# A change to a kernel

A Trainium2 kernel in raw Bass. Each change is traced through the code before it is run; then its result is given, and at the end why.

## The inputs

The reference program's inputs, by name, type and shape:

~~~text
x: float32 [4, 1024, 1024]
fside_BxSxS_0: float32 [4, 1024, 1024]
cond_512: float32 [4, 256]
L0_cond_w: float32 [1024]
L0_cond_u: float32 [1024]
L0_ffn_workspace: float32 [16, 1024]
L0_ffn_compete_w: float32 [16, 1024]
L0_ffn_compete_b: float32 [16]
L0_ffn_write_w: float32 [1024, 1024]
L0_ffn_write_b: float32 [1024]
L0_ffn_in_proj_w: float32 [3072, 1024]
L0_ffn_in_proj_b: float32 [3072]
L0_ffn_out_proj_w: float32 [1024, 1024]
L0_ffn_out_proj_b: float32 [1024]
L0_ffn_ig_w: float32 [1, 1024]
L0_ffn_ig_b: float32 [1]
L0_ffn_norm_pre_w: float32 [1024]
L0_ffn_norm_post_w: float32 [1024]
~~~

## The kernel

This version passes the check below. Parts that the changes do not touch are left out, as marked.

~~~python
import concourse.bass as bass
from concourse import mybir
from contextlib import ExitStack
fp32 = mybir.dt.float32
bf16 = mybir.dt.bfloat16
ALU = mybir.AluOpType
ACT = mybir.ActivationFunctionType
AXX = mybir.AxisListType.X
P = 128
B, T, C = 4, 1024, 1024
TD = 256
S, K = 16, 4
H = C // 64
NC = C // P
NT = B * NC
BS = B * S
HS = H * S
HP = H // 2
Q = 4
TQ = T // Q
EXP_CAP = 10686474581524.463
ER_CAP = 2.0 ** 62
BIG = 3.0e38
SCALE = 0.125
def wait(eng, sem, count):
    if not (isinstance(count, int) and count <= 0):
        eng.wait_ge(sem, count)
def exists(n):
    return not isinstance(n, int) or 0 <= n < NT
def over_tiles(eng, body, lag):
    fill = 4
    for n in range(fill):
        body(n, n % 2)
    with eng.Fori(fill // 2, NT // 2 - 1) as j:
        for p in range(2):
            body(j * 2 + p, p)
    for n in range(NT - 2, NT + lag):
        body(n, n % 2)
def build(nc, xT, kT, x, cond, w_cols, u_cols, work_t, cw_cols, npre_cols, cb_col, wr_T, wr_b, wq, wk_T,
          wv_T, bq_cols, bk_cols, bv_cols, wo_T, wo_b, npost, out):
    with ExitStack() as ctx:
        def sb(name, shape, dt=fp32):
            return ctx.enter_context(nc.sbuf_tensor(name, shape, dt))
        def sem(name):
            return ctx.enter_context(nc.semaphore(name))
        x0T_d = nc.dram_tensor("x0T_scratch", [NT, P, T], fp32).ap()
        x1T_d = nc.dram_tensor("x1T_scratch", [NT, P, C], fp32).ap()
        A_d = nc.dram_tensor("A_scratch", [B, HP, P, NC * 32], fp32).ap()
        Bm_d = nc.dram_tensor("B_scratch", [B, 2, P, C], fp32).ap()
        sb_d = nc.dram_tensor("score_bias_scratch", [B, HP, 32], fp32).ap()
        xres = sb("xres", [P, NT, NC, P])
        ident = sb("ident", [P, P])
        cwz = sb("cwz", [P, NC, 32])
        cws = sb("cws", [P, 2, 32])
        sumsq_w = sb("sumsq_w", [P, 32])
        fold = sb("fold", [P, S])
        rows = sb("rows", [P, P])
        ones_row, head0_row = rows[0:1, :], [rows[64:65, :], rows[96:97, :]]
        tiny = sb("tiny", [P, 4])
        decay = sb("decay", [P, B, NC])
        gain = sb("gain", [P, B, NC])
        ucol = sb("ucol", [P, NT])
        wcol = sb("wcol", [P, NT])
        small = sb("small", [P, 32])
        cbcol = sb("cbcol", [BS, 1])
        bqc = sb("bqc", [P, HP])
        bkc = sb("bkc", [P, HP])
        bvc = sb("bvc", [P, HP])
        nprec = sb("nprec", [P, NC])
        top8 = sb("top8", [BS, 24])
        hstat = sb("hstat", [P, 4])
        work = sb("work", [P, 18944])
        def cut(at, n):
            return work[:, at:at + n]
        banks = [ctx.enter_context(nc.psum_tensor(f"bank{i}", [P, 2 * 512], fp32)) for i in range(4)]
# ... lines 76 to 83 left out
        def csem(name):
            cond_sems.append(cond_ctx.enter_context(nc.semaphore(name)))
            return cond_sems[-1]
# ... lines 87 to 90 left out
        def constants_sp(sp):
            sp.dma_start(kbuf[0], kT[0, :, :]).then_inc(k_in[0], 16)
            sp.dma_start(condb.rearrange("p (b d) -> p b d", b=B),
                         cond.rearrange("(o b) d -> o b d", o=1).broadcast_to([P, B, TD])).then_inc(cin, 16)
            for dst, src in ((wcol[:], w_cols), (ucol[:], u_cols), (cwraw, cw_cols), (nprec[:], npre_cols),
                             (cbcol[:], cb_col), (bqc[:], bq_cols), (bkc[:], bk_cols), (bvc[:], bv_cols)):
# ... lines 97 to 110 left out
        def constants_dve(dve):
            n = [0]
            def step(ins):
                n[0] += 1
                ins.then_inc(c_dve, 1)
                dve.wait_ge(c_dve, n[0])
# ... lines 117 to 125 left out
            dve.wait_ge(cin, 9 * 16)
            step(nc.vector.tensor_reduce(small[:, 0:4], condb.rearrange("p (b d) -> p b d", b=B), AXX, ALU.add))
            step(nc.vector.tensor_tensor(cwz[:, :, 0:S], cwraw.rearrange("p (c s) -> p c s", c=NC),
                                         nprec[:].rearrange("p (c o) -> p c o", o=1).broadcast_to([P, NC, S]),
                                         ALU.mult))
            dve.wait_ge(c_act, 3)
            step(nc.vector.tensor_scalar(small[:, 8:12], small[:, 4:8], 1.0, None, ALU.add))
            step(nc.vector.reciprocal(small[:, 12:16], small[:, 8:12]))
            step(nc.vector.tensor_scalar(small[:, 16:20], small[:, 12:16], 0.5, 0.5, ALU.mult, ALU.add))
            step(nc.vector.tensor_scalar(small[:, 20:24], small[:, 12:16], 0.2, 0.8, ALU.mult, ALU.add))
            half = small[:, 16:20].rearrange("p (b o) -> p b o", o=1).broadcast_to([P, B, NC])
            g4 = small[:, 20:24].rearrange("p (b o) -> p b o", o=1).broadcast_to([P, B, NC])
            step(nc.vector.tensor_tensor(decay[:], wcol[:].rearrange("p (b c) -> p b c", b=B), half, ALU.mult))
            step(nc.vector.tensor_copy(gain[:], g4))
            step(nc.vector.memset(head0_row[1], 0.0))
            step(nc.vector.memset(head0_row[1].rearrange("o (b r) -> o b r", b=B)[:, :, 0:S], 1.0))
        def constants_act(act):
            act.wait_ge(cin, 9 * 16)
            nc.scalar.activation(wcol[:], wcol[:], ACT.Exp).then_inc(c_act, 1)
            act.wait_ge(c_act, 1)
            nc.scalar.activation(wcol[:], wcol[:], ACT.Exp, scale=-1.0).then_inc(c_act, 1)
            act.wait_ge(c_dve, 10)
            nc.scalar.activation(small[:, 4:8], small[:, 0:4], ACT.Exp, scale=-1.0).then_inc(c_act, 1)
# ... lines 149 to 159 left out
        lgacc = cut(17408, B * TQ).rearrange("p (b t) -> p b t", b=B)
        ps_num = banks[0:2]
        ps_nat = banks[2]
        ps_lg = banks[3]
        x0_out = csem("x0_out")
        ek_raw, eu_raw, er_raw = csem("ek_raw"), csem("eu_raw"), csem("er_raw")
# ... lines 166 to 172 left out
        with nc.Block() as block:
            @block.sync
            def _(sp):
                def body(n, p):
                    if exists(n + 1) and not (isinstance(n, int) and n == 0):
                        wait(sp, dv_used, n)
                        sp.dma_start(kbuf[1 - p], kT[n + 1, :, :]).then_inc(k_in[1 - p], 16)
                    if exists(n) and not (isinstance(n, int) and n == 0):
                        wait(sp, s_ok, n - 1)
                        sp.dma_start(rbuf[p], xT[n, :, :]).then_inc(r_in[p], 16)
                    if exists(n - 2):
                        wait(sp, x0_ok, n - 1)
                        sp.dma_start(x0T_d[n - 2, :, :], x0T).then_inc(x0_out, 16)
                constants_sp(sp)
                over_tiles(sp, body, 2)
                sp.wait_ge(x0_out, 16 * NT)
            @block.scalar
            def _(act):
                def exp_k(n, p):
                    wait(act, k_in[p], (n // 2 + 1) * 16)
                    wait(act, ek_ok, n)
                    nc.scalar.activation(ekr, kbuf[p], ACT.Exp).then_inc(ek_raw, 1)
                def exp_uk(n, p):
                    wait(act, delta_ok, n)
                    nc.scalar.activation(eur, kbuf[p], ACT.Exp, bias=ucol[:, bass.ds(n, 1)]).then_inc(eu_raw, 1)
                nc.scalar.preload_act_table_set("natural_log_exp_and_others")
                exp_k(0, 0)
                constants_act(act)
                exp_uk(0, 0)
                act.wait_ge(c_dve, 19)
                def body(n, p):
                    if exists(n - 1):
                        wait(act, er_ok, n)
                        nc.scalar.activation(rbuf[1 - p], rbuf[1 - p], ACT.Ln, bias=1.0).then_inc(l1_ok, 1)
                        wait(act, den_ok, n)
                        d = den[1 - p]
                        nc.scalar.activation(d, d, ACT.Relu, bias=tiny[:, 0:1]).then_inc(guard_ok, 1)
                        wait(act, guard_ok, n)
                        nc.scalar.activation(d, d, ACT.Ln, bias=tiny[:, 1:2]).then_inc(l2_ok, 1)
                    if exists(n):
                        wait(act, r_in[p], (n // 2 + 1) * 16)
                        nc.scalar.activation(rbuf[p], rbuf[p], ACT.Exp, scale=-1.0).then_inc(er_raw, 1)
                    if exists(n - 2):
                        wait(act, x0_ok, n - 1)
                        wait(act, lg_ok, n - 2)
                        nc.scalar.activation(sq, x0T, ACT.Square).then_inc(sq_ok, 1)
                        nc.scalar.activation(cws[:, p, :], cwz[:, (n - 2) % NC, :], ACT.Copy).then_inc(cws_ok, 1)
                    if exists(n + 1):
                        exp_k(n + 1, 1 - p)
                        exp_uk(n + 1, 1 - p)
                    if exists(n - 1):
                        wait(act, s_ok, n)
                        nc.scalar.activation(den[1 - p], den[1 - p], ACT.Exp, scale=-1.0).then_inc(y_ok, 1)
                    if exists(n - 2):
                        wait(act, lg_ok, n - 1)
                        nc.scalar.activation(lgacc[:, (n - 2) // NC, :], ps_lg[:, 0:TQ], ACT.Copy).then_inc(lg_add, 1)
                        wait(act, nat_ok, n - 1)
                        nc.scalar.activation(xres[:, n - 2, :, :].rearrange("p a c -> p (a c)"), ps_nat[:, :],
                                             ACT.Copy).then_inc(nat_ev, 1)
                over_tiles(act, body, 2)
            @block.vector
            def _(dve):
                constants_dve(dve)
                nc.vector.memset(lgacc, 0.0).then_inc(lg_zero, 1)
                def body(n, p):
                    if exists(n):
                        wait(dve, ek_raw, n + 1)
                        wait(dve, df_ok, n)
                        nc.vector.tensor_scalar(ek, ekr, EXP_CAP, None, ALU.min).then_inc(ek_ok, 1)
                    if exists(n - 1):
                        wait(dve, er_raw, n)
                        nc.vector.tensor_scalar(rbuf[1 - p], rbuf[1 - p], ER_CAP, None, ALU.min).then_inc(er_ok, 1)
                    if exists(n):
                        wait(dve, ek_ok, n + 1)
                        wait(dve, nb_ok, n)
                        nc.vector.tensor_tensor(ekv, ek, kbuf[p], ALU.mult).then_inc(ekv_ok, 1)
                        wait(dve, eu_raw, n + 1)
                        wait(dve, den_ok, n - 1)
                        nc.vector.scalar_tensor_tensor(delta[p], eur, EXP_CAP, ek, ALU.min, ALU.subtract)\
                            .then_inc(delta_ok, 1)
                    if exists(n - 2):
                        wait(dve, y_ok, n - 1)
                        wait(dve, num_ok, n - 1)
                        wait(dve, x0_out, (n - 2) * 16)
                        wait(dve, lg_ok, n - 2)
                        wait(dve, nat_ok, n - 2)
                        g = gain[:].rearrange("p b c -> p (b c)")[:, bass.ds(n - 2, 1)]
                        nc.vector.scalar_tensor_tensor(x0T, ps_num[p][:, :], g, den[p], ALU.mult, ALU.mult)\
                            .then_inc(x0_ok, 1)
                    if exists(n):
                        dec = decay[:].rearrange("p b c -> p (b c)")[:, bass.ds(n, 1)].broadcast_to([P, T])
                        wait(dve, sum1_ok, n)
                        nc.vector.tensor_tensor_scan(db[:, ::-1], dec, ek[:, ::-1], 0.0, ALU.mult, ALU.add)\
                            .then_inc(db_ok, 1)
                        wait(dve, x0_ok, n - 1)
                        nc.vector.tensor_tensor_scan(den[p], dec, ek, 0.0, ALU.mult, ALU.add).then_inc(df_ok, 1)
                        wait(dve, ekv_ok, n + 1)
                        wait(dve, num_ok, n)
                        nc.vector.tensor_tensor_scan(nf, dec, ekv, 0.0, ALU.mult, ALU.add).then_inc(nf_ok, 1)
                        nc.vector.tensor_tensor_scan(nb[:, ::-1], dec, ekv[:, ::-1], 0.0, ALU.mult, ALU.add)\
                            .then_inc(nb_ok, 1)
                over_tiles(dve, body, 3)
            @block.gpsimd
            def _(pool):
                constants_pool(pool)
                def body(n, p):
                    if exists(n):
                        wait(pool, delta_ok, n + 1)
                        nc.gpsimd.tensor_tensor(kbuf[p], delta[p], kbuf[p], ALU.mult).then_inc(dv_ok, 1)
                    if exists(n - 1):
                        wait(pool, l1_ok, n)
                        wait(pool, l2_ok, n)
                        nc.gpsimd.tensor_tensor(den[1 - p], den[1 - p], rbuf[1 - p], ALU.add).then_inc(s_ok, 1)
                    if exists(n):
                        wait(pool, df_ok, n + 1)
                        wait(pool, db_ok, n + 1)
                        nc.gpsimd.tensor_tensor(den[p], den[p], db, ALU.add).then_inc(sum1_ok, 1)
                        wait(pool, sum1_ok, n + 1)
                        nc.gpsimd.tensor_tensor(den[p], den[p], delta[p], ALU.add).then_inc(den_ok, 1)
                over_tiles(pool, body, 1)
            @block.tensor
            def _(pe):
                pe.wait_ge(c_id, 8)
                def body(n, p):
                    def numerator(v, have, used, k):
                        wait(pe, have, n + 1)
                        for h in range(2):
                            cols = slice(512 * h, 512 * h + 512)
                            last = nc.tensor.matmul(ps_num[p][:, cols], ident[:], v[:, cols], start=(k == 0),
                                                    stop=(k == 2), skip_group_check=True)
                        if used:
                            last.then_inc(used, 1)
                    if exists(n - 2):
                        wait(pe, x0_ok, n - 1)
                        wait(pe, nat_ev, n - 2)
                        for tc in range(NC):
                            last = nc.tensor.transpose(ps_nat[:, tc * P:(tc + 1) * P], x0T[:, tc * P:(tc + 1) * P],
                                                       ident[:])
                        last.then_inc(nat_ok, 1)
                    if exists(n):
                        numerator(kbuf[p], dv_ok, dv_used, 0)
                    if exists(n - 2):
                        wait(pe, sq_ok, n - 1)
                        wait(pe, cws_ok, n - 1)
                        if isinstance(n, int) and n == 2:
                            pe.wait_ge(lg_zero, 1)
                        wait(pe, lg_add, n - 2)
                        nc.tensor.matmul(ps_lg[:, 0:TQ], ident[:], lgacc[:, (n - 2) // NC, :], start=True,
                                         stop=False, skip_group_check=True)
                        for k, (w, v) in enumerate(((cws[:, p, :], x0T), (sumsq_w[:], sq))):
                            for q in range(Q):
                                last = nc.tensor.matmul(ps_lg[32 * q:32 * q + 32, 0:TQ], w,
                                                        v[:, q * TQ:(q + 1) * TQ], start=False, stop=(k == 1),
                                                        skip_group_check=True)
                        last.then_inc(lg_ok, 1)
                    if exists(n):
                        numerator(nf, nf_ok, None, 1)
                        numerator(nb, nb_ok, num_ok, 2)
                over_tiles(pe, body, 2)
        CH = C // 2
# ... lines 333 to 344 left out
        Bmat = [cut(at, 2048).rearrange("p (i x) -> p i x", i=2) for at in (14336, 0)]
        sbias = sb("sbias", [P, 2, HS])
        bias_in = [sem("score_bias_in_0"), sem("score_bias_in_1")]
        lognat = cut(16384, NC * BS).rearrange("p (t x) -> p t x", t=NC)
# ... lines 349 to 353 left out
        def stage_sem(held, name):
            if name not in held:
                held[name] = sem(name)
            return held[name]
        def load_bias(sp, t, b):
            wait(sp, bias_in[t], 16 * b)
            sp.dma_start(sbias[:, b % 2, :], sb_d[b:b + 1, :, :].rearrange("o h r -> o (h r)").broadcast_to([P, HS]))\
                .then_inc(bias_in[t], 16)
        xTb = [cut(at, 1024).rearrange("p (c t) -> p c t", c=NC) for at in (3072, 2048)]
        xT_in = [[sem(f"xT_in_{t}_even"), sem(f"xT_in_{t}_odd")] for t in range(2)]
        def load_x(sp, t, b, tc, m, p):
            if t == 0:
                src = x0T_d[b * NC:(b + 1) * NC, :, bass.ds(tc * P, P)].rearrange("c p t -> p c t")
            else:
                src = x1T_d[m, :, :].rearrange("p (c t) -> p c t", c=NC)
            sp.dma_start(xTb[p], src).then_inc(xT_in[t][p], 16)
        b_out = [[sem(f"B_out_{t}_{i}") for i in range(4)] for t in range(2)]
        def slot_of(i):
            k = i - HP
            return (k % 2, k // 2) if k < 6 else (k % 4, 0)
        def head(t):
            def hsem(name):
                return stage_sem(head_sems, f"head_{name}")
# ... lines 377 to 389 left out
            ss_ps, kn_ok, vn_ok, kt_ps, vt_ps = (hsem(x) for x in ("ssq_ps", "kk_nat", "vv_nat", "kkT_ps", "vvT_ps"))
            prod_ps, ev_a, ev_d, sb_ps, sb_ok = (hsem(x) for x in ("prod_ps", "ev_act", "ev_dve", "sb_ps", "sb"))
            psA, psB, psX, ps3 = banks[0], banks[1], banks[3], banks[2]
            psC, psK = ps3[:, 0:512], ps3[:, 512:1024]
            psW, psT = psB[:, 0:512], psB[:, 512:1024]
            def prod(i):
                return banks[(0, 3)[i % 2] if i < HP else (0, 3, 1, 2)[i % 4]]
            def wait_product(eng, i, copies=3):
                if i >= 0:
                    eng.wait_ge(ev_d if i % 2 else ev_a,
                                2 * (i // 2 + 1) if i < HP else HP + 3 * ((i - HP) // 2) + copies)
            def keep_warm(ps, n):
                for _ in range(n):
                    nc.tensor.matmul(ps[:, 0:512], ident[:], xres[:, 0, 0:4, :], start=True, stop=True)
            with nc.Block() as block:
                @block.sync
                def _(sp):
                    def piece(slot, w, i):
                        sp.dma_start(ring[slot], w[:, 4 * i:4 * i + 4, :]).then_inc(w_in[slot], 16)
                    piece(0, wr_T, 0)
                    piece(1, wr_T, 1)
                    if t == 0:
                        sp.wait_ge(lgt_ps, 1)
                        for h in range(2):
                            half = slice(CH * h, CH * h + CH)
                            sp.dma_start(obrow[h], wo_b[half].rearrange("(o c) -> o c", o=1)).then_inc(c_in, 16)
                            sp.dma_start(ws[64 * h:64 * h + 64, :], work_t[:, half]).then_inc(c_in, 16)
                        sp.dma_start(npb, npost.rearrange("(o c) -> o c", o=1).broadcast_to([P, C])).then_inc(c_in, 16)
                    for h in range(2):
                        sp.dma_start(wbb[64 * h:64 * h + 64, :], wr_b[CH * h:CH * h + CH]
                                     .rearrange("(o c) -> o c", o=1).broadcast_to([BS, CH])).then_inc(c_in, 16)
                    for slot, w, i, free, count in ((2, wk_T, 0, wt_ps, 1), (0, wk_T, 1, wr_ps, 1),
                                                    (1, wv_T, 0, wr_ps, 2), (2, wv_T, 1, kk_ps, 1),
                                                    (0, wq, 0, kk_ps, 2), (1, wq, 1, vv_ps, 1)):
                        sp.wait_ge(free, count)
                        piece(slot, w, i)
                    sp.wait_ge(sb_ok, 2)
                    for h in range(2):
                        sp.dma_start(sb_d[:, 4 * h:4 * h + 4, :].rearrange("(o b) h s -> o h b s", o=1),
                                     sbrow[h].rearrange("o (h b s) -> o h b s", h=4, b=B)).then_inc(st_s, 16)
                    for i in range(HP):
                        wait_product(sp, i)
                        sp.dma_start(A_d[2:B, i, :, :].rearrange("b p x -> p b x"),
                                     stageA[i % 4].rearrange("p (b x) -> p b x", b=2)).then_inc(st_a[i % 4], 16)
                        if i % 2:
                            sp.dma_start(ring[i // 4][:, i % 4 - 1:i % 4 + 1, :], wo_T[:, i - 1:i + 1, :])\
                                .then_inc(wo_in[i // 2], 16)
                    sp.wait_ge(st_s, 32)
                    load_bias(sp, t, 0)
                    for i in range(HP, 2 * HP):
                        k, r32 = (i - HP) // 4, (i - HP) % 4 * 32
                        wait_product(sp, i, 3 if slot_of(i)[1] else 1)
                        for b in range(2, B):
                            slot = slot_of(i)[0]
                            sp.dma_start(Bm_d[b, k, r32:r32 + 32, :], stageB[slot][32 * b - 64:32 * b - 32, :])\
                                .then_inc(b_out[t][slot], 16)
                        if i == HP + 3:
                            load_bias(sp, t, 1)
                            load_x(sp, t, 0, 0, 0, 0)
                    for i in range(4):
                        sp.wait_ge(st_a[i], 16 * 2)
                @block.tensor
                def _(pe):
# ... lines 453 to 490 left out
                    def unfold(ps, src, done):
                        for j in range(4):
                            last = nc.tensor.transpose(ps[:, j * P:(j + 1) * P], src[:, j * P:(j + 1) * P], ident[:])
                        last.then_inc(done, 1)
# ... lines 495 to 526 left out
                    for i in range(2 * HP):
                        hp, slot = i % HP, i % HP // 4
                        ps = prod(i)
                        if i < HP + 2:
                            wait_product(pe, i - 2)
                        elif i >= HP + 4:
                            wait_product(pe, i - 4)
                        if i < HP:
                            if i % 4 == 0:
                                pe.wait_ge(w_in[slot], 16 * 3)
                            for c in range(NC):
                                last = nc.tensor.matmul(ps[:, c * P:(c + 1) * P],
                                                        ring[slot][:, hp % 4, c * P:(c + 1) * P], kkz[:, hp, :, :],
                                                        start=True, stop=True)
                        else:
                            pe.wait_ge(vv_ok, 4)
                            if i % 2 == 0:
                                pe.wait_ge(wo_in[hp // 2], 16)
                            for h in range(2):
                                cols = slice(512 * h, 512 * h + 512)
                                last = nc.tensor.matmul(ps[:, cols], vvz[:, hp, :, :], ring[slot][:, hp % 4, cols],
                                                        start=True, stop=(hp > 0))
                                if hp == 0:
                                    last = nc.tensor.matmul(ps[:, cols], head0_row[h], obrow[h],
                                                            start=False, stop=True)
                        last.then_inc(prod_ps, 1)
                    wait_product(pe, 2 * HP - 4)
                    keep_warm(prod(2 * HP - 4), 3)
                def copy_product(eng, copy, i):
                    eng.wait_ge(prod_ps, i + 1)
                    done, ps = ev_d if i % 2 else ev_a, prod(i)
                    if i < HP:
                        new = ps[:, :].rearrange("p (c b r) -> p b c r", c=NC, b=B)
                        copy(Amat[:, :, i, :].rearrange("p b (c r) -> p b c r", c=NC), new[:, 0:2, :, :])\
                            .then_inc(done, 1)
                        wait(eng, st_a[i % 4], 16 * (i // 4))
                        copy(stageA[i % 4].rearrange("p (b c r) -> p b c r", b=2, c=NC), new[:, 2:B, :, :])\
                            .then_inc(done, 1)
                    else:
                        k, r32 = (i - HP) // 4, (i - HP) % 4 * 32
                        slot, held = slot_of(i)
                        if not held:
                            copy(stageB[slot], ps[64:P, :]).then_inc(done, 1)
                        for b in range(2):
                            if i < HP + 2:
                                for j in (2 * b, 2 * b + 1):
                                    eng.wait_ge(st_a[j], 16 * 2)
                            copy(Bmat[k][r32:r32 + 32, b, :], ps[32 * b:32 * b + 32, :]).then_inc(done, 1)
                        if held:
                            eng.wait_ge(b_out[t][slot], 32 * held)
                            copy(stageB[slot], ps[64:P, :]).then_inc(done, 1)
                @block.gpsimd
                def _(pool):
                    for s in cond_sems if t == 0 else tail_sems.values():
                        pool.sem_clear(s)
                @block.scalar
                def _(act):
                    nc.scalar.preload_act_table_set("natural_log_exp_and_others")
                    if t == 0:
                        act.wait_ge(lgt_ps, 1)
                        ss = psA[:, :].rearrange("p (g q r) -> p g q r", g=2 * B, q=Q)[:, :, :, S]
                        sm = small[:].rearrange("p (g q) -> p g q", g=2 * B)
                        nc.scalar.activation(sm, ss, ACT.Ln, bias=tiny[:, 2:3], scale=1.0 / C).then_inc(nat_ln, 1)
                        act.wait_ge(nat_ln, 1)
                        nc.scalar.activation(small[:], small[:], ACT.Exp, scale=-0.5).then_inc(nat_rstd, 1)
                    act.wait_ge(lgT_ps, 1)
                    nc.scalar.activation(lgT[0:BS, 0:T], psB[0:BS, :], ACT.Identity, bias=cbcol[:]).then_inc(lgT_ok, 1)
                    act.wait_ge(sel_ok, 2)
                    nc.scalar.activation(top8[:, 16:20], top8[:, 0:4], ACT.Exp, bias=top8[:, 20:21],
                                         accum_out=top8[:, 21:22]).then_inc(e4_ok, 1)
                    nc.scalar.activation(ew[0:BS, :], lgT[0:BS, 0:T], ACT.Exp, bias=top8[:, 20:21]).then_inc(e_ok, 1)
                    act.wait_ge(xb_ps, 1)
                    nc.scalar.activation(Xb[:, 0:512], psX[:, 0:512], ACT.Copy).then_inc(xb_a, 1)
                    act.wait_ge(t2_ok, 1)
                    nc.scalar.activation(nat[0], tsum, ACT.Square, accum_out=hstat[:, 0:1]).then_inc(ssq_ok, 1)
                    act.wait_ge(ss_ps, 1)
                    nc.scalar.activation(hstat[:, 1:2], psT[:, 0:1], ACT.Ln, bias=tiny[:, 2:3], scale=1.0 / C)\
                        .then_inc(ln_ok, 1)
                    act.wait_ge(ln_ok, 1)
                    nc.scalar.activation(hstat[:, 2:3], hstat[:, 1:2], ACT.Exp, scale=-0.5).then_inc(rs_ok, 1)
                    act.wait_ge(kk_ps, 2)
                    nc.scalar.activation(nat[0], psK, ACT.Copy).then_inc(kn_ok, 1)
                    act.wait_ge(vv_ps, 2)
                    nc.scalar.activation(nat[1], psC, ACT.Copy).then_inc(vn_ok, 1)
                    for i in range(0, 16, 2):
                        copy_product(act, lambda o, x: nc.scalar.activation(o, x, ACT.Copy), i)
                @block.vector
                def _(dve):
                    nc.vector.memset(WTz, 0.0).then_inc(wtz0, 1)
                    nc.vector.memset(lgT[0:BS, T:T + 4], BIG).then_inc(wtz0, 1)
                    if t == 0:
                        dve.wait_ge(nat_rstd, 1)
                        for b in range(B):
                            src = psA[:, b * 256:(b + 1) * 256].rearrange("p (h q r) -> p h q r", h=2, q=Q)
                            rst = small[:, b * 8:(b + 1) * 8].rearrange("p (h q o) -> p h q o", h=2, o=1)
                            dst = lognat[:, :, b * S:(b + 1) * S].rearrange("p (q h) s -> p h q s", h=2)
                            nc.vector.tensor_tensor(dst, src[:, :, :, 0:S], rst.broadcast_to([P, 2, Q, S]),
                                                    ALU.mult).then_inc(lognat_ok, 1)
                    dve.wait_ge(lgT_ok, 1)
                    nc.vector.max(top8[:, 0:8], lgT[0:BS, 0:T]).then_inc(dtop, 1)
                    dve.wait_ge(dtop, 1)
                    nc.vector.tensor_copy(top8[:, 8:12], top8[:, 0:4]).then_inc(sel_ok, 1)
                    nc.vector.tensor_scalar(top8[:, 20:21], top8[:, 0:1], -1.0, None, ALU.mult).then_inc(sel_ok, 1)
                    dve.wait_ge(sel_ok, 1)
                    dve.wait_ge(wtz0, 2)
                    nc.vector.match_replace(repl[0:BS, 0:T + 4], top8[:, 8:16], lgT[0:BS, 0:T + 4], -BIG)\
                        .then_inc(repl_ok, 1)
                    dve.wait_ge(repl_ok, 1)
                    nc.vector.tensor_tensor(repl[0:BS, 0:T], repl[0:BS, 0:T], lgT[0:BS, 0:T], ALU.not_equal)\
                        .then_inc(mask_ok, 1)
                    dve.wait_ge(e4_ok, 1)
                    nc.vector.reciprocal(top8[:, 22:23], top8[:, 21:22]).then_inc(mask_ok, 1)
                    dve.wait_ge(mask_ok, 2)
                    dve.wait_ge(e_ok, 1)
                    nc.vector.scalar_tensor_tensor(ew[0:BS, :], repl[0:BS, 0:T], top8[:, 22:23], ew[0:BS, :],
                                                   ALU.mult, ALU.mult).then_inc(w_ok, 1)
                    dve.wait_ge(wt_ps, 1)
                    nc.vector.tensor_copy(WTz[:, :, :, 0:S], psC.rearrange("p (t b s) -> p t b s", t=NC, b=B))\
                        .then_inc(wtz_ok, 1)
                    dve.wait_ge(c_in, 16 * (7 if t == 0 else 2))
                    nc.vector.tensor_tensor(wbb, wbb, ws, ALU.add).then_inc(t1_ok, 1)
                    dve.wait_ge(xb_ps, 1)
                    nc.vector.tensor_copy(Xb[:, 512:1024], psX[:, 512:1024]).then_inc(xb_d, 1)
                    dve.wait_ge(xbt_ps, 1)
                    nc.vector.tensor_copy(XbT.rearrange("p c (b s) -> p c b s", b=B),
                                          psA[:, :].rearrange("p (c b r) -> p c b r", c=NC, b=B)[:, :, :, 0:S])\
                        .then_inc(xbt_ok, 1)
                    nc.vector.memset(cut(8192, 2048), 0.0).then_inc(kz, 1)
                    dve.wait_ge(wr_ps, 2)
                    dve.wait_ge(t1_ok, 1)
                    nc.vector.tensor_tensor(tsum, psW, wbb, ALU.add).then_inc(t2_ok, 1)
                    dve.wait_ge(rs_ok, 1)
                    for h in range(2):
                        rows = slice(64 * h, 64 * h + 64)
                        nc.vector.scalar_tensor_tensor(ws[rows, :], tsum[rows, :], hstat[rows, 2:3],
                                                       npb[rows, CH * h:CH * h + CH], ALU.mult, ALU.mult)\
                            .then_inc(ws_ok, 1)
                    dve.wait_ge(wst_ps, 1)
                    nc.vector.tensor_copy(wsT.rearrange("p (h j) x -> p j h x", h=2),
                                          psC.rearrange("p (j h x) -> p j h x", j=4, h=2)).then_inc(wsT_ok, 1)
                    dve.wait_ge(kz, 1)
                    for ps, z, bias, have, done in ((psT, kkz, bkc, kt_ps, kk_ok), (psW, vvz, bvc, vt_ps, vv_ok)):
                        dve.wait_ge(have, 1)
                        for h in range(2):
                            for e in range(2):
                                rows = slice(64 * e, 64 * e + 64)
                                nc.vector.tensor_tensor(
                                    z[rows, 4 * h:4 * h + 4, :, S * e:S * e + S],
                                    ps[rows, :].rearrange("p (j g b s) -> p j g b s", j=4, g=2, b=B)[:, :, h, :, :],
                                    bias[rows, 4 * h:4 * h + 4].rearrange("p (h o i) -> p h o i", o=1, i=1)
                                    .broadcast_to([64, 4, B, S]), ALU.add).then_inc(done, 1)
                        if z is kkz:
                            dve.wait_ge(sb_ps, 1)
                            for h in range(2):
                                nc.vector.tensor_copy(sbrow[h], psK[32 * h:32 * h + 1, :]).then_inc(sb_ok, 1)
                    for i in range(1, 16, 2):
                        copy_product(dve, nc.vector.tensor_copy, i)
        x1s = [cut(4096 + 1024 * i, 1024) for i in (0, 1)]
        y = cut(6144, C)
        sc = [cut(7168 + 256 * i, 256) for i in (0, 1)]
        att, attT = cut(7680, 256), cut(7936, 256)
        x1T, lp = cut(8192, C), cut(9216, P)
        xo = [cut(8192, C), cut(9216, C)]
        junks = [cut(9344, 512).bitcast(bf16), cut(16384, 512).bitcast(bf16)]
        stat = sb("stat", [P, 8])
        mx, den16 = sb("mx", [P, H]), sb("den16", [P, H])
        def tail(t):
            first = t == 0
            junk = junks[t]
            def tsem(name):
                return stage_sem(tail_sems, f"tail_{name}")
            x1_out, xo_in = (
                [tsem(f"{v}_even"), tsem(f"{v}_odd")] for v in ("x1_out", "xo_in"))
            sc_ps, mx_ok, sub_ok, e_ok, sum_ok, rc_ok, att_ok = (
                tsem(v) for v in ("scores_ps", "max", "sub", "exp", "sum", "rcp", "att"))
            bias_ok, mat_in = tsem("bias"), tsem("matrices_in")
            at_ps, at_ev, o_ps, y_ok, ssq_ok, ln_ok, rs_ok, x1_ok = (
                tsem(v) for v in ("attT_ps", "attT", "out_ps", "y", "ssq", "ln", "rstd", "x1"))
            saved = tsem("x1_saved")
            if first:
                x1T_out, xt_ps, xt_ev, ssq2_ok, ln2_ok, rs2_ok, l_ps, lp_ok, l2_ps, l_ok = (
                    tsem(v) for v in ("x1T_out", "x1T_ps", "x1T", "ssq2", "ln2", "rstd2", "l_ps", "lp",
                                      "l2_ps", "logits"))
            else:
                fin = tsem("final")
            def wait_Bm(eng):
                for k in range(4):
                    eng.wait_ge(b_out[t][k], 32 * (3, 3, 1, 1)[k])
            ps_s = [banks[0][:, 0:256], banks[0][:, 512:768]]
            ps_at, ps_l = banks[1][:, 0:256], banks[1][:, 512:640]
            ps_l2 = banks[1][:, 640:656]
            ps_o, ps_x = banks[2], banks[3]
            with nc.Block() as block:
                @block.sync
                def _(sp):
                    def store(m, p):
                        if first:
                            wait(sp, xt_ev, m + 1)
                            sp.dma_start(x1T_d[m, :, :], x1T).then_inc(x1T_out, 16)
                        else:
                            wait(sp, fin, m + 1)
                            sp.dma_start(out[m, :, :], x1s[p]).then_inc(x1_out[p], 16)
                    def load_residual(m, p):
                        if not first:
                            wait(sp, fin, m - 1)
                            sp.dma_start(xo[p], x[m, :, :]).then_inc(xo_in[p], 16)
                    def step(b, tc, m, p):
                        if not (isinstance(m, int) and m == 0):
                            wait(sp, sc_ps, m - 1)
                            load_x(sp, t, b, tc, m, p)
                        if exists(m - 4):
                            store(m - 4, p)
                        if exists(m - 2):
                            load_residual(m - 2, p)
                    wait_Bm(sp)
                    for b in range(B):
                        if b == 0:
                            for tc in range(4):
                                step(0, tc, tc, tc % 2)
                        else:
                            with sp.Fori(0, 2) as j:
                                for p in range(2):
                                    step(b, j * 2 + p, j * 2 + (b * NC + p), p)
                        for tc in range(4, NC):
                            if 2 <= b + 1 < B:
                                i, part = (b + 1) % 2, tc % 2
                                if tc == 4:
                                    wait(sp, o_ps, NC * b)
                                    wait(sp, mat_in, 64 * (b - 1))
                                if tc < 6:
                                    sp.dma_start(Amat[:, i, 4 * part:4 * part + 4, :],
                                                 A_d[b + 1, 4 * part:4 * part + 4, :, :].rearrange("h p x -> p h x"))\
                                        .then_inc(mat_in, 16)
                                else:
                                    sp.dma_start(Bmat[part][:, i, :], Bm_d[b + 1, part, :, :]).then_inc(mat_in, 16)
                            step(b, tc, b * NC + tc, tc % 2)
                        if 2 <= b + 1 < B:
                            sp.wait_ge(mat_in, 64 * b)
                            load_bias(sp, t, b + 1)
                    for m in range(NT - 4, NT):
                        store(m, m % 2)
                        if m + 2 < NT:
                            load_residual(m + 2, m % 2)
                    if first:
                        sp.wait_ge(x1T_out, 16 * NT)
                    else:
                        for p in range(2):
                            sp.wait_ge(x1_out[p], 16 * NT // 2)
                @block.tensor
                def _(pe):
                    def scores(m, p, part):
                        i = m // NC % 2
                        if part == 0:
                            wait(pe, bias_in[t], (m // NC + 1) * 16)
                            wait(pe, xT_in[t][p], (m // 2 + 1) * 16)
                            wait(pe, bias_ok, m - 1)
                        for c in range(4 * part, 4 * part + 4):
                            last = nc.tensor.matmul(ps_s[p], xTb[p][:, c, :], Amat[:, i, :, c * 32:c * 32 + 32],
                                                    start=(c == 0), stop=(c == NC - 1))
                        if part == 1:
                            last.then_inc(sc_ps, 1)
                    def body(m, p):
                        if exists(m + 1):
                            scores(m + 1, 1 - p, 0)
                        if exists(m):
                            wait(pe, att_ok, m + 1)
                            wait(pe, at_ev, m)
                            for k in range(2):
                                last = nc.tensor.transpose(ps_at[:, k * P:(k + 1) * P], att[:, k * P:(k + 1) * P],
                                                           ident[:])
                            last.then_inc(at_ps, 1)
                        if exists(m + 1):
                            scores(m + 1, 1 - p, 1)
                        if exists(m):
                            i = m // NC % 2
                            wait(pe, at_ev, m + 1)
                            wait(pe, y_ok, m)
                            for k in range(2):
                                for h in range(2):
                                    cols = slice(512 * h, 512 * h + 512)
                                    last = nc.tensor.matmul(ps_o[:, cols], attT[:, k * P:(k + 1) * P],
                                                            Bmat[k][:, i, cols], start=(k == 0), stop=(k == 1),
                                                            skip_group_check=True)
                            last.then_inc(o_ps, 1)
                        if first and exists(m - 2):
                            wait(pe, xt_ev, m - 1)
                            wait(pe, l_ok, m - 2)
                            for c in range(NC):
                                q = c % Q
                                last = nc.tensor.matmul(ps_l[32 * q:32 * q + 32, :], cwz[:, c, :],
                                                        x1T[:, c * P:(c + 1) * P], start=(c < Q), stop=(c >= Q),
                                                        skip_group_check=True)
                            last.then_inc(l_ps, 1)
                        if first and exists(m - 1):
                            wait(pe, x1_ok, m)
                            for c in range(NC):
                                last = nc.tensor.transpose(ps_x[:, c * P:(c + 1) * P],
                                                           x1s[1 - p][:, c * P:(c + 1) * P], ident[:])
                            last.then_inc(xt_ps, 1)
                        if first and exists(m - 2):
                            wait(pe, lp_ok, m - 1)
                            nc.tensor.matmul(ps_l2, lp, fold[:], start=True, stop=True).then_inc(l2_ps, 1)
                    scores(0, 0, 0)
                    scores(0, 0, 1)
                    over_tiles(pe, body, 2 if first else 0)
                @block.vector
                def _(dve):
                    def submax(m, p):
                        s3 = sc[p].rearrange("p (h s) -> p h s", h=H)
                        wait(dve, sc_ps, m + 1)
                        wait(dve, bias_in[t], (m // NC + 1) * 16)
                        nc.vector.tensor_tensor(sc[p], ps_s[p], sbias[:, m // NC % 2, :], ALU.add)\
                            .then_inc(bias_ok, 1)
                        wait(dve, bias_ok, m + 1)
                        nc.vector.tensor_reduce(mx[:], s3, AXX, ALU.max).then_inc(mx_ok, 1)
                        wait(dve, mx_ok, m + 1)
                        nc.vector.tensor_tensor(s3, s3,
                                                mx[:].rearrange("p (h o) -> p h o", o=1).broadcast_to([P, H, S]),
                                                ALU.subtract).then_inc(sub_ok, 1)
                    def body(m, p):
                        if exists(m):
                            e3 = sc[p].rearrange("p (h s) -> p h s", h=H)
                            wait(dve, e_ok, m + 1)
                            nc.vector.tensor_reduce(den16[:], e3, AXX, ALU.add).then_inc(sum_ok, 1)
                            wait(dve, sum_ok, m + 1)
                            nc.vector.reciprocal(den16[:], den16[:]).then_inc(rc_ok, 1)
                            wait(dve, rc_ok, m + 1)
                            wait(dve, at_ps, m)
                            nc.vector.tensor_tensor(att.rearrange("p (h s) -> p h s", h=H), e3,
                                                    den16[:].rearrange("p (h o) -> p h o", o=1)
                                                    .broadcast_to([P, H, S]), ALU.mult).then_inc(att_ok, 1)
                        if first and exists(m - 3):
                            n = m - 3
                            wait(dve, l2_ps, m - 2)
                            wait(dve, rs2_ok, m - 2)
                            nc.vector.tensor_scalar(lognat[:, n % NC, bass.ds(n // NC * S, S)], ps_l2,
                                                    stat2[1 - p][:, 2:3],
                                                    None, ALU.mult).then_inc(l_ok, 1)
                        if exists(m - 1):
                            n = m - 1
                            wait(dve, o_ps, m)
                            wait(dve, x1_ok, m - 1)
                            nc.vector.tensor_tensor(y.rearrange("p (c x) -> p c x", c=NC),
                                                    ps_o[:, :].rearrange("p (c x) -> p c x", c=NC),
                                                    xres[:, bass.ds(n // NC * NC, NC), n % NC, :],
                                                    ALU.add).then_inc(y_ok, 1)
                        if exists(m + 1):
                            submax(m + 1, 1 - p)
                        if exists(m - 1):
                            wait(dve, rs_ok, m)
                            if not first:
                                wait(dve, x1_out[1 - p], (m - 1) // 2 * 16)
                            else:
                                wait(dve, saved, m - 2)
                                wait(dve, xt_ps, m - 2)
                                wait(dve, ssq2_ok, m - 2)
                            nc.vector.scalar_tensor_tensor(x1s[1 - p], y, stat[:, 2:3], npb, ALU.mult, ALU.mult)\
                                .then_inc(x1_ok, 1)
                    submax(0, 0)
                    over_tiles(dve, body, 3 if first else 1)
                @block.scalar
                def _(act):
                    nc.scalar.preload_act_table_set("natural_log_exp_and_others")
                    def expo(m, p):
                        wait(act, sub_ok, m + 1)
                        nc.scalar.activation(sc[p], sc[p], ACT.Exp, scale=SCALE).then_inc(e_ok, 1)
                    def body(m, p):
                        if exists(m):
                            wait(act, at_ps, m + 1)
                            wait(act, o_ps, m)
                            nc.scalar.activation(attT, ps_at, ACT.Copy).then_inc(at_ev, 1)
                        if exists(m - 1):
                            wait(act, y_ok, m)
                            nc.scalar.activation(junk, y, ACT.Square, accum_out=stat[:, 0:1]).then_inc(ssq_ok, 1)
                            wait(act, ssq_ok, m)
                            nc.scalar.activation(stat[:, 1:2], stat[:, 0:1], ACT.Ln, bias=tiny[:, 2:3],
                                                 scale=1.0 / C).then_inc(ln_ok, 1)
                            wait(act, ln_ok, m)
                            nc.scalar.activation(stat[:, 2:3], stat[:, 1:2], ACT.Exp, scale=-0.5).then_inc(rs_ok, 1)
                        if exists(m + 1):
                            expo(m + 1, 1 - p)
                        if first and exists(m - 2):
                            wait(act, l_ps, m - 1)
                            nc.scalar.activation(lp, ps_l, ACT.Copy).then_inc(lp_ok, 1)
                        if first and exists(m - 1):
                            q = stat2[1 - p]
                            wait(act, x1_ok, m)
                            wait(act, l_ok, m - 2)
                            nc.scalar.activation(junk, x1s[1 - p], ACT.Square, accum_out=q[:, 0:1])\
                                .then_inc(ssq2_ok, 1)
                            wait(act, ssq2_ok, m)
                            nc.scalar.activation(q[:, 1:2], q[:, 0:1], ACT.Ln, bias=tiny[:, 2:3],
                                                 scale=1.0 / C).then_inc(ln2_ok, 1)
                            wait(act, ln2_ok, m)
                            nc.scalar.activation(q[:, 2:3], q[:, 1:2], ACT.Exp, scale=-0.5).then_inc(rs2_ok, 1)
                            wait(act, xt_ps, m)
                            wait(act, l_ps, m - 1)
                            wait(act, x1T_out, (m - 1) * 16)
                            nc.scalar.activation(x1T, ps_x[:, :], ACT.Copy).then_inc(xt_ev, 1)
                    expo(0, 0)
                    if first:
                        wait_Bm(act)
                    over_tiles(act, body, 2 if first else 1)
                if first:
                    @block.gpsimd
                    def _(pool):
                        for s in head_sems.values():
                            pool.sem_clear(s)
                        def body(m, p):
                            wait(pool, x1_ok, m + 1)
                            nc.gpsimd.tensor_copy(xres[:, bass.ds(m // NC * NC, NC), m % NC, :],
                                                  x1s[p].rearrange("p (c x) -> p c x", c=NC)).then_inc(saved, 1)
                        over_tiles(pool, body, 0)
                else:
                    @block.gpsimd
                    def _(pool):
                        def body(m, p):
                            wait(pool, x1_ok, m + 1)
                            wait(pool, xo_in[p], (m // 2 + 1) * 16)
                            nc.gpsimd.tensor_tensor(x1s[p], x1s[p], xo[p], ALU.add).then_inc(fin, 1)
                        over_tiles(pool, body, 0)
        stat2 = [sb("stat_even", [P, 4]), sb("stat_odd", [P, 4])]
        for t in range(2):
            head(t)
            if t == 0:
                cond_ctx.close()
            tail(t)
def kernel(**inputs):
    import numpy as np
    import concourse.bacc as bacc
    from concourse.bass_utils import run_bass_kernel_spmd
    i = {k: np.asarray(v) for k, v in inputs.items()}
    def cols(v, rep=1):
        return np.tile(v.reshape(-1, P).T, (1, rep))
    def chunked(w):
        return w.reshape(-1, P, w.shape[1]).transpose(1, 0, 2)
    ipw, ipb = i["L0_ffn_in_proj_w"], i["L0_ffn_in_proj_b"]
    arrays = {
        "xT": i["x"].transpose(0, 2, 1).reshape(NT, P, T),
        "kT": i["fside_BxSxS_0"].transpose(0, 2, 1).reshape(NT, P, T),
        "x_nat": i["x"].reshape(NT, P, C),
        "cond": i["cond_512"],
        "w_cols": cols(i["L0_cond_w"], B),
        "u_cols": cols(i["L0_cond_u"], B),
        "workspace": np.tile(i["L0_ffn_workspace"], (B, 1)),
        "cw_cols": chunked(i["L0_ffn_compete_w"].T).reshape(P, NC * S),
        "npre_cols": cols(i["L0_ffn_norm_pre_w"]),
        "cb_col": np.tile(i["L0_ffn_compete_b"], B).reshape(BS, 1),
        "wr_T": chunked(i["L0_ffn_write_w"].T),
        "wr_b": i["L0_ffn_write_b"],
        "wq": chunked(ipw[:C]),
        "wk_T": chunked(ipw[C:2 * C].T),
        "wv_T": chunked(ipw[2 * C:].T),
        "bq_cols": cols(ipb[:C]),
        "bk_cols": cols(ipb[C:2 * C]),
        "bv_cols": cols(ipb[2 * C:]),
        "wo_T": chunked(i["L0_ffn_out_proj_w"].T),
        "wo_b": i["L0_ffn_out_proj_b"],
        "npost": i["L0_ffn_norm_post_w"],
    }
    nc = bacc.Bacc("TRN2", target_bir_lowering=False, num_devices=1)
    fed, args = {}, []
    for name, a in arrays.items():
        a = np.ascontiguousarray(a)
        fed[f"in_{name}"] = a
        args.append(nc.dram_tensor(f"in_{name}", a.shape, mybir.dt.from_np(a.dtype), kind="ExternalInput").ap())
    args.append(nc.dram_tensor("out_0", [NT, P, C], fp32, kind="ExternalOutput").ap())
    build(nc, *args)
    r = run_bass_kernel_spmd(nc, [fed], core_ids=[0])
    return r.results[0]["out_0"].reshape(B, T, C)
~~~

## The check

Each version is built for the chip and then run in the instruction-level simulator with its race detector on. The run must end, and the outputs must be finite and agree with the reference within bounds. A version can fail by a data race, a semaphore race, a deadlock, NaN or inf, wrong values, a read of memory that it has not written, or a refusal by the build. The simulator fills memory that was never written with NaN and refuses most reads of bytes that still belong to an earlier tile. The race detector takes semaphore waits and drains, with what follows from them, as order. Queue order serves between TensorE's matmuls and transposes, except in the row-tile case below; on another engine it does not order a compute instruction's write after an earlier compute instruction's read, whatever the distance. It also counts as data races, when nothing orders them, two engines on one PSUM bank and 32-partition quadrant, reads included; two matmuls from different row tiles of one tiling mode into one bank and quadrant; and two Pool instructions in which different Q7 cores both read or both write the same 16 partitions, the cores being counted from each operand's start partition. A wait on an engine's compute instruction covers its earlier compute instructions. Most reads of SBUF or PSUM bytes last written under another tensor's name are refused, padding included.

## Change 1, to the kernel above

~~~diff
--- before.py
+++ after.py
@@ -716,6 +716,7 @@
             ps_at, ps_l = banks[1][:, 0:256], banks[1][:, 512:640]
             ps_l2 = banks[1][:, 640:656]
             ps_o, ps_x = banks[2], banks[3]
+            rcp, mxp = (den16[:], mx[:]) if first else (banks[3][:, 512:528], banks[3][:, 528:544])
             with nc.Block() as block:
                 @block.sync
                 def _(sp):
@@ -838,10 +839,10 @@
                         nc.vector.tensor_tensor(sc[p], ps_s[p], sbias[:, m // NC % 2, :], ALU.add)\
                             .then_inc(bias_ok, 1)
                         wait(dve, bias_ok, m + 1)
-                        nc.vector.tensor_reduce(mx[:], s3, AXX, ALU.max).then_inc(mx_ok, 1)
+                        nc.vector.tensor_reduce(mxp, s3, AXX, ALU.max).then_inc(mx_ok, 1)
                         wait(dve, mx_ok, m + 1)
                         nc.vector.tensor_tensor(s3, s3,
-                                                mx[:].rearrange("p (h o) -> p h o", o=1).broadcast_to([P, H, S]),
+                                                mxp.rearrange("p (h o) -> p h o", o=1).broadcast_to([P, H, S]),
                                                 ALU.subtract).then_inc(sub_ok, 1)
                     def body(m, p):
                         if exists(m):
@@ -849,11 +850,11 @@
                             wait(dve, e_ok, m + 1)
                             nc.vector.tensor_reduce(den16[:], e3, AXX, ALU.add).then_inc(sum_ok, 1)
                             wait(dve, sum_ok, m + 1)
-                            nc.vector.reciprocal(den16[:], den16[:]).then_inc(rc_ok, 1)
+                            nc.vector.reciprocal(rcp, den16[:]).then_inc(rc_ok, 1)
                             wait(dve, rc_ok, m + 1)
                             wait(dve, at_ps, m)
                             nc.vector.tensor_tensor(att.rearrange("p (h s) -> p h s", h=H), e3,
-                                                    den16[:].rearrange("p (h o) -> p h o", o=1)
+                                                    rcp.rearrange("p (h o) -> p h o", o=1)
                                                     .broadcast_to([P, H, S]), ALU.mult).then_inc(att_ok, 1)
                         if first and exists(m - 3):
                             n = m - 3
~~~

### Trace

1. The hunks in order.
   - Hunk 1 adds the names `rcp` and `mxp` in `tail`. For `first` they are `den16[:]` and `mx[:]`. Otherwise they are `banks[3][:, 512:528]` and `banks[3][:, 528:544]`, fp32 PSUM, 16 columns each.
   - Hunk 2 sends the max reduction to `mxp` and makes the subtract read `mxp`.
   - Hunk 3 sends the reciprocal to `rcp` and makes the `att` multiply read `rcp`. The sum still goes to `den16`. No semaphore changes.

2. The first tail. With `t == 0`, the aliases name the same SBUF bytes as before. The reciprocal is in place on `den16` and the reduction writes `mx`. Every instruction in this tail is unchanged.

3. Location and shape in the second tail. Each `banks[i]` holds 1024 fp32 columns, or two 2 KiB banks. Columns 512 to 543 lie at bytes 2048 to 2175, all in the second bank of `banks[3]`. `H = 1024 // 64 = 16`, so 512:528 and 528:544 have exactly H columns and do not overlap. The rearrange to `[P, H, 1]` and broadcast to `[P, 16, 16]` match `s3` and `e3`.

4. Operand legality. Does any VectorE instruction now take two PSUM tensors? The Trainium skill's PSUM page says a second PSUM tensor input would be read as zeros.
   - Max: input `s3` in SBUF, output in PSUM.
   - Subtract: `s3` in SBUF, `mxp` in PSUM, output in SBUF.
   - Reciprocal: `den16` in SBUF, output in PSUM.
   - `att` multiply: `e3` in SBUF, `rcp` in PSUM, output in SBUF.

   Each has at most one PSUM input, and both PSUM outputs are 4-byte fp32 at aligned addresses, as the same page requires. GpSimd and DMA touch neither slice.

5. Bank sharing in tail 1. Could another engine use `banks[3]` at the same time? `ps_s` is in `banks[0]`, `ps_at`, `ps_l` and `ps_l2` are in `banks[1]`, and `ps_o` is `banks[2]`. `ps_x = banks[3]` is written only under `if first and exists(m - 1)` on PE and read only under the same test on ACT. In tail 1 VectorE alone uses this bank, so no two-engine conflict arises there.

6. Leftover use from `head(1)`. `prod(i)` gives `banks[3]` for i = 1, 3, 5, 7, 9 and 13. All are odd, so VectorE evacuates them. For i = 13 it waits `prod_ps` ≥ 14 before copying, so PE's writes precede that copy. Products 14 and 15 use `banks[1]` and `banks[2]`, and the closing `keep_warm(prod(12), 3)` uses `banks[0]`. ACT's printed read of `psX` covers 0:512, the other bank, early in the head. In `submax(0, 0)` the add increments `bias_ok`, and `wait(dve, bias_ok, 1)` precedes the first write to `mxp`; that wait covers the earlier VectorE copies. The crossing closes on printed waits.

7. Read after write. At m = 0 the max increments `mx_ok`, then `wait(dve, mx_ok, 1)` precedes the subtract. The reciprocal increments `rc_ok`, then `wait(dve, rc_ok, 1)` precedes the multiply. At m = 15 both counts are 16, at m = 31 both are 32. Each slice is written before its first read, under the `bank3` tensor name. `has_written` bits do not matter because no matmul accumulates here.

8. Write after read on `mxp`. Subtract 0 increments `sub_ok` to 1; `expo(0, 0)` waits for it and increments `e_ok`; `body(0)` waits `e_ok` ≥ 1 before `submax(1, 1)` overwrites `mxp`. For a middle m = 15, `e_ok` ≥ 16 follows subtract 15 before max 16. At m = 31, `exists(32)` is false and no further max runs.

9. Write after read on `rcp`. Does multiply 0 finish reading before reciprocal 1 writes? In `body(1)`, `wait(dve, e_ok, 2)` follows ACT's wait on `sub_ok` ≥ 2. Subtract 1 is issued after multiply 0 on VectorE, and a wait covers the engine's earlier instructions. The following `sum_ok` ≥ 2 wait covers multiply 0 again. `den16` is rewritten by sum 1 only after `e_ok` ≥ 2, which covers reciprocal 0 as well. The same relation holds at m = 31 with `e_ok` ≥ 32.

10. Values and progress. Arithmetic and dtype stay fp32, and no wait or increment count moved, so neither a cycle nor a numerical difference follows.

11. The riskiest new access is the max write into `banks[3]` at the start of tail 1. It is closed by `wait(dve, bias_ok, m + 1)` together with the head's odd products all being evacuated by VectorE. No fault remains; the forecast is a pass.

Verdict before the run: it passes the check (chance of passing: 95 in 100).

### Result

The version passed the check. It also gave the right result on a Trainium2 chip.

## Why change 1 passed

A near version failed with a data race:

~~~text
PsumBankConflict: PSUM bank conflict (core 0): DVE WRITE(bank0) and the earlier PE WRITE(bank0) both use PSUM bank 0, partitions 0-31, and nothing orders them: the earlier instruction is PE instruction #1070 and engine DVE is only synchronized with PE instructions through #1062.
Prior Instruction I-2039 :  PE Matmult out=[dt.float32@bank0_set:[[1024, 128], [1, 256]]] in=[dt.float32@work_set+10336:[[18944, 128], [256, 8], [1, 32]], dt.float32@work_set+3456:[[18944, 128], [1, 128]]] start_tensor_calc=False stop_tensor_calc=False tile_size=(128, 128) tile_position=(0, 0) 
[cut]
~~~

From that version to this one (the hunks that bear on the fault; one other is left out):

~~~diff
--- before.py
+++ after.py
@@ -716,6 +716,6 @@
             ps_at, ps_l = banks[1][:, 0:256], banks[1][:, 512:640]
             ps_l2 = banks[1][:, 640:656]
-            rden, pmax = banks[0][:, 256:272], banks[0][:, 272:288]
             ps_o, ps_x = banks[2], banks[3]
+            rcp, mxp = (den16[:], mx[:]) if first else (banks[3][:, 512:528], banks[3][:, 528:544])
             with nc.Block() as block:
                 @block.sync
@@ -840,8 +840,8 @@
                             .then_inc(bias_ok, 1)
                         wait(dve, bias_ok, m + 1)
-                        nc.vector.tensor_reduce(pmax, s3, AXX, ALU.max).then_inc(mx_ok, 1)
+                        nc.vector.tensor_reduce(mxp, s3, AXX, ALU.max).then_inc(mx_ok, 1)
                         wait(dve, mx_ok, m + 1)
                         nc.vector.tensor_tensor(s3, s3,
-                                                pmax.rearrange("p (h o) -> p h o", o=1).broadcast_to([P, H, S]),
+                                                mxp.rearrange("p (h o) -> p h o", o=1).broadcast_to([P, H, S]),
                                                 ALU.subtract).then_inc(sub_ok, 1)
                     def body(m, p):
@@ -851,9 +851,9 @@
                             nc.vector.tensor_reduce(den16[:], e3, AXX, ALU.add).then_inc(sum_ok, 1)
                             wait(dve, sum_ok, m + 1)
-                            nc.vector.reciprocal(rden, den16[:]).then_inc(rc_ok, 1)
+                            nc.vector.reciprocal(rcp, den16[:]).then_inc(rc_ok, 1)
                             wait(dve, rc_ok, m + 1)
                             wait(dve, at_ps, m)
                             nc.vector.tensor_tensor(att.rearrange("p (h s) -> p h s", h=H), e3,
-                                                    rden.rearrange("p (h o) -> p h o", o=1)
+                                                    rcp.rearrange("p (h o) -> p h o", o=1)
                                                     .broadcast_to([P, H, S]), ALU.mult).then_inc(att_ok, 1)
                         if first and exists(m - 3):
~~~

The easiest place to break is bank sharing. In the second tail `rcp` and `mxp` lie in columns 512 to 543 of `banks[3]`, the second 2 KiB bank. PE's only tail writes there, through `ps_x`, stand under `if first and exists(m - 1)`, and ACT's read of it is under `first` too. The expression `if first else` keeps the two values in SBUF during the tail that does use `ps_x`.

The near version put both values in `banks[0][:, 256:288]`, in the same 2 KiB bank as `ps_s[0] = banks[0][:, 0:256]`. The message shows a 256-column matmul into bank 0, reading work+3456 = 3072 + 3·128, which is `c == 3` of an even tile's scores. PE issues part 0 of those scores ahead, while VectorE handles the preceding odd tile. VectorE's `sc_ps` wait covers only that odd tile's scores. The unordered VectorE write is likely the max reduction or the reciprocal; the message does not name which. The `bias_ok` wait protects the add's read of `ps_s`, and the write to `pmax` comes after that increment.

Disjoint columns do not help: the rule, from the Trainium skill's PSUM page and the message, is by bank and quadrant.

The trace in hindsight. Step 5 decided it: in the second tail no PE or ACT instruction touches `banks[3]`. Step 6 closes the crossing from `head(1)`: the odd products 1, 3, 5, 7, 9 and 13 use `banks[3]`, VectorE evacuates them, and product 12's warm-up uses `banks[0]`. Steps 8 and 9 close the write-after-read on both slices through `e_ok` and `sum_ok`. Step 6 did not mention that part of the head's PE code is left out; the products printed after it and their `prod_ps` waits close that gap, since PE is in order. The pass in the simulator and the right result on the chip agree.

To carry over. When small VectorE results move into spare PSUM columns, list every other engine that uses the same 2 KiB bank in that phase, including matmuls issued a tile ahead, because disjoint columns of one bank and quadrant still conflict.
